# A change to a kernel

A Trainium2 kernel in raw Bass. Each change is traced through the code before it is run; then its result is given, and at the end why.

## The inputs

From the reference program:

~~~python
kernel_name = 'mk_decoder_postln_d1_seqx_r8_5c6ec9'
~~~

The reference program's inputs, by name, type and shape:

~~~text
x: float32 [16, 64, 256]
ctx_1024: float32 [16, 64, 128]
L0_attn_Wq: float32 [256, 256]
L0_attn_Wk: float32 [256, 256]
L0_attn_Wv: float32 [256, 256]
L0_attn_Wo: float32 [256, 256]
L0_attn_Wbeta: float32 [256, 16]
L0_attn_ln_w: float32 [16, 16]
L0_attn_ln_b: float32 [16, 16]
L0_attn_Wg1: float32 [256, 16]
L0_attn_Wg2: float32 [16, 256]
L0_attn_norm_w: float32 [256]
L0_xattn_Wq: float32 [256, 2048]
L0_xattn_Wk: float32 [128, 2048]
L0_xattn_Wv: float32 [128, 2048]
L0_xattn_Wo: float32 [2048, 256]
L0_xattn_gq: float32 [128]
L0_xattn_gk: float32 [128]
L0_ffn_w_gate_up: float32 [1408, 256]
L0_ffn_w_down: float32 [256, 704]
~~~

## The kernel

This version passes the check below. Parts that the changes do not touch are left out, as marked.

~~~python
from contextlib import ExitStack
import concourse.bass as bass
from concourse import mybir
F32 = mybir.dt.float32
BF16 = mybir.dt.bfloat16
ALU = mybir.AluOpType
ACT = mybir.ActivationFunctionType
AX = mybir.AxisListType
P = 128
B, T, D = 16, 64, 256
H, DH, C = 16, 16, 16
NCH = T // C
KT = D // P
XH, XD, CD = 16, 128, 128
FF = 704
NT = B * T // P
CW = KT * B * C
G = KT * B
NW1 = 2 * FF // P
NK2 = (FF + P - 1) // P
FFL = FF - (NK2 - 1) * P
FP = FF // 2
ROUND = 12582912.0
# ... lines 24 to 35 stand in the diff
    with stack:
        slab_words = 53200
        stack.enter_context(nc.sbuf_tensor("slab", [P, slab_words], F32))
        base = nc.sbuf_base - slab_words * 4
        cursor = [0]
        at_of = {}
        def place(name, words, dtype=F32, parts=P, over=None):
            n = words if dtype == F32 else words * 2
            if over:
                at_of[name] = at_of[over]
                return nc.alloc_sbuf_tensor_at(name, [parts, n], dtype, offset=base + at_of[over] * 4)
            at_of[name] = cursor[0]
            t = nc.alloc_sbuf_tensor_at(name, [parts, n], dtype, offset=base + cursor[0] * 4)
            cursor[0] += (words + 7) // 8 * 8
            assert cursor[0] <= slab_words, (name, cursor[0])
            return t
        ident = place("ident", P)
# ... lines 53 to 56 left out
        eps_t = place("eps_t", 8)
        mhalf = place("mhalf", 16)
        gqs = place("gqs", 8)
        gks = place("gks", 8)
        ctx2 = place("ctx2", B * CD)
# ... lines 62 to 67 left out
        ogt = place("ogt", KT * B * T)
        kt_at = cursor[0]
        kt = place("kt", XH * B * T)
        after_kt = cursor[0]
        cursor[0] = kt_at
        w1n = place("w1n", NW1 * D)
        w1q = place("w1q", NW1 * D // 2, BF16)
        w2n = place("w2n", KT * FF)
        xwv = place("xwv", XH * XD)
# ... lines 77 to 102 stand in the diff
        wbg = place("wbg", KT * P)
        wg1 = place("wg1", KT * DH)
        wg2 = place("wg2", D)
# ... lines 106 to 112 stand in the diff
        cursor[0] = chain_at
        khR, xc, sq, xh, gw = (place(n, CW) for n in ("khR", "xc", "sq", "xh", "gw"))
        gx = place("gx", CW, over="sq")
        dd = place("dd", CW, over="khR")
        uR = place("uR", CW, over="sq")
        uT = place("uT", CW, over="xc")
        ubt = place("ubt", 2 * CW, over="xh")
        ub = place("ub", 2 * CW)
        st = place("st", 2 * CW)
        sup = place("sup", CW)
        m1, m2, vs, sdc, rs, rn = (place(n, G) for n in ("m1", "m2", "vs", "sdc", "rs", "rn"))
        qhR, oxc, osq, oR = (place(n, CW) for n in ("qhR", "oxc", "osq", "oR"))
        om, ovs, osd, ors = (place(n, G) for n in ("om", "ovs", "osd", "ors"))
        cursor[0] = max(cursor[0], prelim_end)
# ... lines 127 to 143 stand in the diff
        qjunk = place("qjunk", BANK)
        assert cursor[0] <= at_of["xwk"]
        cxp = place("cxp", XH * P)
        gs, sg, us, hh_ = (place(n, FF) for n in ("gs", "sg", "us", "hh"))
        hq = place("hq", FF // 2, BF16)
        assert cursor[0] <= at_of["qbR"]
        cursor[0] = at_of["qbR"]
        qt = place("qt", XH * P)
        pr = place("pr", 2 * XH * T)
        qraw_ss, rq, mx, sm, rsm = (place(n, XH) for n in ("qss", "rq", "mx", "sm", "rsm"))
        assert cursor[0] <= chain_at
# ... lines 155 to 160 stand in the diff
                sems[name] = stack.enter_context(nc.semaphore(name))
            return sems[name]
        def groups(ap, w):
            return ap.rearrange("p (g w) -> p g w", w=w)
        def spread(ap, n, w):
            return ap.rearrange("p (g o) -> p g o", o=1).broadcast_to([P, n, w])
        def per_feature(ap):
            return ap.rearrange("p (a o w) -> p a o w", o=1, w=32).broadcast_to([P, KT, B // 2, 32])
# ... lines 169 to 181 left out
        for kind, by in (("k", "dve"), ("q", "act"), ("v", "dve")):
# ... lines 183 to 185 left out
        for half in range(2):
# ... lines 187 to 203 left out
        index_of = {(k, key): n for n, (k, key, _) in enumerate(jobs)}
# ... lines 205 to 218 left out
        turn_of = {t[:3]: n for n, t in enumerate(turns)}
        def turn_emptied(kind, i, n=0):
            at = turn_of[(kind, i, n)]
            by = turns[at][3]
            return sem("turn_" + by), sum(1 for t in turns[:at + 1] if t[3] == by)
        tps = []
        for i, cur, prev, last2, last3, nxt, nxt2 in pipeline():
            tps += [("pt", i - 1, 0), ("pt", i - 1, 1)] * prev
            tps += [("qt", i, 0), ("qt", i, 1), ("qt", i, 2)] * cur
            tps += [("xqt", i - 2, 0)] * last2
            tps += [("qt", i, 3)] * cur
# ... lines 230 to 242 stand in the diff
            def load(dst, src, name):
                sp.dma_start(dst, src).then_inc(sem("ld_" + name), 16)
            def load_x():
                flat = x.rearrange("b t d -> (b t) d")
                for half in range(2):
                    load(xn[:, half * 4 * D:(half + 1) * 4 * D].rearrange("p (i d) -> p i d", d=D),
                         flat[half * 512:(half + 1) * 512, :].rearrange("(i p) d -> p i d", p=P), "x")
            load_x()
            for t, w, name in ((wk, Wk, "wk"), (wq, Wq, "wq"), (wv, Wv, "wv"), (wbeta, Wbeta, "wb"), (wg1, Wg1, "wg")):
                load(t[:, :].rearrange("p (k n) -> p k n", k=KT), w.rearrange("(k p) n -> p k n", p=P), name)
            load(w1n[:, :].rearrange("p (k n) -> p k n", n=D), w1_in.rearrange("(k p) n -> p k n", p=P), "w1")
            for t, v in ((wR, ln_w.rearrange("h e -> (h e)")), (bR, ln_b.rearrange("h e -> (h e)")), (nwR, norm_w)):
                for j in range(4):
                    src = v.rearrange("(o a j w) -> o j a w", o=1, j=4, w=32)[:, j]
                    load(t[32 * j:32 * j + 32, :].rearrange("p (a w) -> p a w", w=32), src.broadcast_to([32, KT, 32]), "vec")
            load(w2n[:, :].rearrange("p (k n) -> p k n", n=FF), w2_in.rearrange("(k p) n -> p k n", p=P), "w2")
            for half in range(2):
                load(ctx2[half * T:(half + 1) * T, :].rearrange("p (b c) -> p b c", c=CD), ctx_in.rearrange("b s c -> s b c"), "ctx")
            load(xwv[:, :], XWv, "xwv")
            load(xwo[:, :].rearrange("p (h n) -> p h n", n=D), XWo.rearrange("(h p) n -> p h n", p=XD), "xwo")
            load(xwk[:, :], XWk, "xwk")
# ... lines 264 to 276 stand in the diff
        def _(pe):
            mm = nc.tensor.matmul
            def wait(pair):
                pe.wait_ge(*pair)
            def open_job(kind, *key):
                n = index_of[(kind, key)]
# ... lines 283 to 285 left out
            def done(ins):
                ins.then_inc(sem("job_done"), 1)
            pe.wait_ge(sem("consts"), 2)
# ... lines 289 to 299 left out
            for kind, w in (("k", wk), ("q", wq), ("v", wv)):
                pe.wait_ge(sem("ld_w" + kind), 16)
# ... lines 302 to 321 left out
            pe.wait_ge(sem("ld_ctx"), 32)
# ... lines 323 to 351 left out
            wait(emptied_by(index_of[("xwvt", (3,))]))
# ... lines 353 to 358 left out
            wait(emptied_by(index_of[("s1", (2,))]))
            pe.wait_ge(sem("diag_ready"), 2)
            bk = open_job("s2", 0)
            done(mm(bank(bk, D), ones[:, :], diag[:, 0:D], start=True, stop=True))
            pe.wait_ge(sem("w2q_ready"), 1)
            for n in range(2):
                bk = open_job("w2t", n)
                o = bank(bk).bitcast(BF16)
                for t in range(3):
                    k = n * 3 + t
                    w = P if k < NK2 - 1 else FFL
                    for r in range(KT):
# ... lines 371 to 397 stand in the diff
                        yield g, j, slice(32 * j, 32 * j + 32)
            def scores_ttt(c):
                pe.wait_ge(sem("kb_ready"), c + 1)
                if c >= 1:
                    pe.wait_ge(sem("at_ready"), c)
                for h in range(KT):
                    for g, j, part in tiles(h):
                        col = ((c * G + g) * 2 + 1) * C
                        last = mm(ps[part, 4 * BANK + g * C:4 * BANK + (g + 1) * C], kb[part, g * 32:(g + 1) * 32],
                                  kq[part, col:col + C], start=True, stop=True)
# ... lines 408 to 429 left out
            for c in range(NCH):
                for n in KEY_UNITS[c][:FIRST_UNITS[c]]:
                    key_unit(n)
                if c < NCH - 1:
                    scores_ttt(c + 1)
                for n in KEY_UNITS[c][FIRST_UNITS[c]:EARLY_UNITS[c]]:
                    key_unit(n)
                own_terms(c, 0)
                own_terms(c, 1)
                for n in KEY_UNITS[c][EARLY_UNITS[c]:]:
                    key_unit(n)
# ... lines 441 to 448 stand in the diff
                    wait(turn_emptied(*turns[at - 2][:3]))
                return 6 + at % 2
            def turn_done(ins):
                ins.then_inc(sem("turn_done"), 1)
            def q_quarter(i, qn):
                n = 4 * i + qn
                if qn == 0:
# ... lines 456 to 483 left out
            def scores(i):
                pe.wait_ge(sem("tp_evac"), tp_of[("qt", i, 3)] + 1)
                if i >= 1:
                    pe.wait_ge(sem("s_read"), i)
# ... lines 488 to 493 left out
            def context_sum(i, n):
                b2, odd = n // 2, n % 2
                if n == 0:
                    pe.wait_ge(sem("tp_evac"), tp_of[("pt", i, 1)] + 1)
                bk = open_turn("cp", i, n)
                rows = slice(odd * T, odd * T + T)
# ... lines 500 to 542 left out
            def ttt_out(i):
                bk = open_turn("wo", i)
                for k in range(KT):
                    last = mm(bank(bk, D), ogt[:, k * B * T + i * P:k * B * T + (i + 1) * P], wo[:, k * D:(k + 1) * D],
                              start=k == 0, stop=k == KT - 1)
                turn_done(last)
            def x1_transpose(i):
                pe.wait_ge(sem("x1_ready"), i + 1)
                bk = open_tp("x1t", i, 0)
                for k in range(KT):
                    last = nc.tensor.transpose(bank(bk, P, k * P), xn[:, i * D + k * P:i * D + (k + 1) * P], ident[:, :])
# ... lines 554 to 560 stand in the diff
                if last3:
                    ffn_down(i - 3)
                if cur:
                    q_quarter(i, 1)
# ... lines 565 to 602 left out
        def _(act):
            A = nc.scalar.activation
# ... lines 605 to 607 left out
            def emptied(ins):
                ins.then_inc(sem("prep_act"), 1)
            def job_at(kind, *key):
                n = index_of[(kind, key)]
                act.wait_ge(sem("job_done"), n + 1)
# ... lines 613 to 619 left out
            for hh in range(KT):
                for half in range(2):
                    bk = job_at("q", hh, half)
                    o = kq[:, :].rearrange("p (c a b t s) -> p c a t b s", c=NCH, a=KT, b=B, t=2)
                    for c in range(2):
                        ins = A(o[:, half * 2 + c, hh, 1], bank(bk, CW // 2, c * (CW // 2)).rearrange("p (b s) -> p b s", s=C), ACT.Silu)
                    emptied(ins)
            act.wait_ge(sem("k_sumsq"), 1)
            act.wait_ge(sem("consts"), 2)
            A(sd[:, :], ss[:, :], ACT.Sqrt, bias=eps_t[:, 0:1], scale=1.0).then_inc(sem("k_root"), 1)
# ... lines 630 to 632 left out
            for half in range(2):
                bk = job_at("beta", half)
                A(bgt[:, half * BANK:(half + 1) * BANK], bank(bk), ACT.Copy).then_inc(sem("bg_copied"), 1)
# ... lines 636 to 653 left out
            for n in range(4):
# ... lines 655 to 657 left out
                emptied(A(w1t[:, (k * NW1 + lo) * P:(k * NW1 + hi) * P], bank(bk).bitcast(BF16)[:, 0:(hi - lo) * P], ACT.Copy))
            for n in range(8):
                bk = job_at("mvo", n)
                emptied(A(mvo[:, n * BANK:(n + 1) * BANK], bank(bk), ACT.Copy))
            bk = job_at("s2", 0)
            emptied(A(s2[:, :], bank(bk, D), ACT.Copy))
            bk = job_at("w2t", 0)
            emptied(A(w2t[:, 0:3 * D], bank(bk).bitcast(BF16)[:, 0:3 * D], ACT.Copy))
            bk = job_at("w2t", 1)
# ... lines 667 to 691 stand in the diff
            for c in range(NCH):
                units = KEY_UNITS[c]
                key_unit(units[0])
                if c > 0:
                    root_of(vs, sdc, "vs_ready", c, "sd_ready")
                for n in units[1:EARLY_UNITS[c]]:
                    key_unit(n)
                if c > 0:
                    root_of(ovs, osd, "ovs_ready", 2 * c, "osd_ready")
                for n in units[EARLY_UNITS[c]:]:
# ... lines 702 to 716 stand in the diff
                return 6 + at % 2
            def freed(ins):
                ins.then_inc(sem("turn_act"), 1)
            def q_quarter(i, qn):
                n = 4 * i + qn
# ... lines 722 to 724 left out
                if n >= 2:
                    j, m = (i, qn - 2) if qn >= 2 else (i - 1, qn + 2)
                    act.wait_ge(sem("tp_done"), tp_of[("qt", j, m)] + 1)
                if qn == 0 and i >= 1:
                    act.wait_ge(sem("rq_ready"), i)
                for t in range(4):
                    h = qn * 4 + t
                    A(qjunk[:, t * P:(t + 1) * P], bank(n % 2, P, t * P), ACT.Square, accum_out=qraw_ss[:, h:h + 1])
                A(qtok[:, (n % 2) * BANK:(n % 2 + 1) * BANK], bank(n % 2), ACT.Copy).then_inc(sem("q_evac"), 1)
            def tp_out(kind, i, n=0):
                at = tp_of[(kind, i, n)]
                src = bank(2 + at % 2)
                act.wait_ge(sem("tp_done"), at + 1)
# ... lines 738 to 744 stand in the diff
                    ins = A(xqt[:, :], src.bitcast(BF16)[:, 0:KT * P], ACT.Copy)
                elif kind == "hqt":
                    o = src.bitcast(BF16)
                    A(hqt[:, 0:(NK2 - 1) * P], o[:, 0:(NK2 - 1) * P], ACT.Copy)
                    ins = A(hqt[0:FFL, (NK2 - 1) * P:NK2 * P], o[0:FFL, (NK2 - 1) * P:NK2 * P], ACT.Copy)
                else:
                    if i >= 2:
                        act.wait_ge(sem("q_done"), 4 * (i - 2) + 4)
                    ins = A(x1t[:, (i % 2) * D:(i % 2 + 1) * D], src[:, 0:D], ACT.Copy)
                ins.then_inc(sem("tp_evac"), 1)
            def context_out(i, n):
                b2, odd = n // 2, n % 2
# ... lines 757 to 761 left out
            def exp_p(i):
                act.wait_ge(sem("z_ready"), i + 1)
                z = pr[:, (i % 2) * XH * T:(i % 2 + 1) * XH * T]
                A(z, z, ACT.Exp, scale=XD ** -0.5).then_inc(sem("e_ready"), 1)
# ... lines 766 to 805 left out
        def _(dve):
            V = nc.vector
            steps = [0]
            def step(ins):
                steps[0] += 1
                ins.then_inc(sem("dve_step"), 1)
                dve.wait_ge(sem("dve_step"), steps[0])
            def emptied(ins):
                ins.then_inc(sem("prep_dve"), 1)
            def job_at(kind, *key):
                n = index_of[(kind, key)]
                dve.wait_ge(sem("job_done"), n + 1)
                return n % 8
            ffn_weights = {"w1": (w1n, NW1, D, w1q, slice(0, NW1)), "w2": (w2n, KT, FF, w2q, slice(NW1, NW1 + KT))}
            def weights_scale(name):
                src, n, w, q, at = ffn_weights[name]
# ... lines 822 to 824 left out
                V.reciprocal(winv[:, at], wsc[:, at]).then_inc(sem(name + "_scale"), 1)
            def weights_rounded(name):
                src, n, w, q, at = ffn_weights[name]
                dve.wait_ge(sem(name + "_scaled"), 1)
                V.tensor_scalar(q[:, 0:n * w], src[:, 0:n * w], ROUND, ROUND, ALU.add, ALU.subtract).then_inc(sem(name + "q_ready"), 1)
            dve.wait_ge(sem("ld_wb"), 16)
            dve.wait_ge(sem("ld_wg"), 16)
            for k in range(KT):
                o = wbg[:, k * P:(k + 1) * P].rearrange("p (m r a) -> p m r a", r=DH // KT, a=KT)
                V.tensor_copy(o, wbeta[:, k * H:(k + 1) * H].rearrange("p (a m o) -> p m o a", a=KT, o=1)
                              .broadcast_to([P, H // KT, DH // KT, KT])).then_inc(sem("wbg_ready"), 1)
# ... lines 836 to 844 left out
            dve.wait_ge(sem("mask_parts"), 1)
            V.tensor_reduce(mask_h[:, :], kb[:, 0:P].rearrange("p (j w) -> p w j", w=32), AX.X, ALU.add).then_inc(sem("masks"), 1)
            V.tensor_reduce(tri[:, :], kb[:, P:2 * P].rearrange("p (j w) -> p w j", w=C), AX.X, ALU.add).then_inc(sem("masks"), 1)
# ... lines 848 to 854 left out
            V.tensor_reduce(ss[:, :], groups(tmp1[:, :], DH), AX.X, ALU.add).then_inc(sem("k_sumsq"), 1)
# ... lines 856 to 867 left out
            dve.wait_ge(sem("prep_act"), emptied_by(index_of[("beta", (1,))])[1])
            V.transpose(sgR[:, 0:B * T], tmp1[:, 0:B * T]).then_inc(sem("tmp_free"), 1)
            dve.wait_ge(sem("tmp_free"), 1)
            step(V.tensor_scalar(negeta[:, :].rearrange("p (c a m) -> p c a m", c=NCH, a=KT),
                                 sgR[:, 0:B * T].rearrange("p (c m d) -> p c d m", c=NCH, d=DH)[:, :, 0:KT], -2.0, None, ALU.mult))
            weights_rounded("w1")
            dve.wait_ge(sem("prep_dve"), sum(1 for j in jobs if j[2] == "dve"))
            V.tensor_tensor(pR[:, :], kR[:, :], pR[:, :], ALU.subtract).then_inc(sem("kv_rows"), 1)
            weights_scale("w2")
            dve.wait_ge(sem("prep_act"), emptied_by(index_of[("q", (1, 1))])[1])
            V.transpose(qbR[:, :], kq_g[:, 1]).then_inc(sem("q_rows"), 1)
            dve.wait_ge(sem("prep_act"), emptied_by(index_of[("gate", (1, 1))])[1])
            V.transpose(sgR[:, :], tmp1[:, :]).then_inc(sem("g_rows"), 1)
            weights_rounded("w2")
# ... lines 882 to 887 stand in the diff
            def a_masked(c):
                dve.wait_ge(sem("a_done"), c + 1)
                m = tri[:, :].rearrange("p (o s) -> p o s", o=1).broadcast_to([P, G, C])
                V.tensor_tensor(ak_g[:, :, 0:C], groups(bank(4), C), m, ALU.mult).then_inc(sem("at_ready"), 1)
            def half_bank(h, lo, hi):
                return ps[:, h * B * GW:(h + 1) * B * GW].rearrange("p (g w) -> p g w", w=GW)[:, :, lo:hi]
            def half_of(t, h, w):
                return groups(t[:, h * B * w:(h + 1) * B * w], w)
            def chain(c):
                own = slice(c * CW, (c + 1) * CW)
                ne = negeta[:, c * G:(c + 1) * G]
# ... lines 899 to 906 left out
                else:
# ... lines 908 to 914 left out
                    V.tensor_reduce(vs[:, :], groups(sq[:, :], DH), AX.X, ALU.add).then_inc(sem("vs_ready"), 1)
# ... lines 916 to 931 left out
                for h in range(KT):
# ... lines 933 to 936 left out
                    V.transpose(ub[:, h * CW:(h + 1) * CW], ubt[:, h * CW:(h + 1) * CW]).then_inc(sem("ub_ready"), 1)
            def after_own_terms(c, h):
                dve.wait_ge(sem("mg_done"), 2 * c + h + 1)
                V.transpose(half_of(qhR, h, C), half_bank(h, C, 2 * C)).then_inc(sem("qh_read"), 1)
                if c < NCH - 1:
                    own = slice(h * CW, (h + 1) * CW)
                    dve.wait_ge(sem("qh_read"), 2 * c + h + 1)
                    if c == 0:
                        V.transpose(groups(st[:, own], 32), half_bank(h, 2 * C, GW)).then_inc(sem("s_ready"), 1)
                    else:
                        step(V.transpose(groups(sup[:, :], 32), half_bank(h, 2 * C, GW)))
                        V.tensor_tensor(st[:, own], st[:, own], sup[:, :], ALU.add).then_inc(sem("s_ready"), 1)
                        dve.wait_ge(sem("s_ready"), 2 * c + h + 1)
            def mean_square(x):
                step(V.tensor_tensor(osq[:, :], x, x, ALU.mult))
                V.tensor_reduce(ovs[:, :], groups(osq[:, :], DH), AX.X, ALU.add).then_inc(sem("ovs_ready"), 1)
# ... lines 953 to 958 left out
            def out_a2(c):
                dve.wait_ge(sem("osd_ready"), 2 * c + 1)
                V.reciprocal(ors[:, :], osd[:, :]).then_inc(sem("ors_ready"), 1)
            def out_b(c):
# ... lines 963 to 965 left out
                V.reciprocal(ors[:, :], osd[:, :]).then_inc(sem("ors_ready"), 1)
            def out_c(c):
                dve.wait_ge(sem("og_final"), c + 1)
# ... lines 969 to 974 stand in the diff
                chain(c)
                if c >= 1:
                    out_b(c - 1)
                after_own_terms(c, 0)
                if 1 <= c < NCH - 1:
                    out_c(c - 1)
                after_own_terms(c, 1)
# ... lines 982 to 987 stand in the diff
                out_a2(c)
            own = slice((NCH - 1) * CW, NCH * CW)
            dve.wait_ge(sem("q_bias"), NCH)
            dve.wait_ge(sem("ors_ready"), 2 * NCH - 1)
            step(V.tensor_tensor(groups(oR[:, :], DH), groups(oxc[:, :], DH), spread(ors[:, :], G, DH), ALU.mult))
            step(V.tensor_tensor(chunk4(oR[:, :]), chunk4(oR[:, :]), per_feature(wR[:, :]), ALU.mult))
            step(V.tensor_tensor(oR[:, :], oR[:, :], qbR[:, own], ALU.add))
            V.tensor_tensor(oR[:, :], oR[:, :], sgR[:, own], ALU.mult).then_inc(sem("og_ready"), 1)
            out_b(NCH - 1)
            dve.wait_ge(sem("ors_ready"), 2 * NCH)
            step(V.tensor_tensor(groups(oR[:, :], DH), groups(oR[:, :], DH), spread(ors[:, :], G, DH), ALU.mult))
            V.tensor_tensor(chunk4(oR[:, :]), chunk4(oR[:, :]), per_feature(nwR[:, :]), ALU.mult).then_inc(sem("og_final"), 1)
            out_c(NCH - 1)
            def turn(kind, i, n=0):
                at = turn_of[(kind, i, n)]
                dve.wait_ge(sem("turn_done"), at + 1)
                return 6 + at % 2
            def freed(ins, kind, i, n=0):
                ins.then_inc(sem("turn_dve"), 1)
                dve.wait_ge(*turn_emptied(kind, i, n))
            norms = [0]
            def norm_stats(src):
                step(V.bn_stats(st6[:, 0:6], src))
                V.bn_aggr(mv[:, 0:2], st6[:, 0:6]).then_inc(sem("var_ready"), 1)
# ... lines 1012 to 1023 left out
            def x3_out(t):
# ... lines 1025 to 1027 left out
                if t >= 2:
                    dve.wait_ge(sem("stored%d" % (t % 2)), 16 * (t // 2))
                norm_apply(x3[:, (t % 2) * D:(t % 2 + 1) * D], rr[:, :]).then_inc(sem("x3_ready"), 1)
                dve.wait_ge(sem("x3_ready"), t + 1)
            dve.wait_ge(sem("ld_x"), 64)
            for i, cur, prev, last2, last3, nxt, nxt2 in pipeline():
# ... lines 1034 to 1042 left out
                if last2:
                    t = i - 2
                    sc = sx[:, 8 * (t % 3):8 * (t % 3) + 1]
                    for n in range(2):
# ... lines 1047 to 1049 left out
                        V.tensor_tensor(us[:, n * FP:(n + 1) * FP], bank(bk, FP), s1[:, FF + n * FP:FF + (n + 1) * FP], ALU.mult).then_inc(sem("turn_dve"), 1)
# ... lines 1051 to 1054 left out
                if nxt2:
                    norm_apply(xn[:, (i + 2) * D:(i + 3) * D], rr[:, :]).then_inc(sem("x1_ready"), 1)
                    dve.wait_ge(sem("x1_ready"), i + 3)
                if cur:
# ... lines 1059 to 1070 stand in the diff
                    quantise((gs[:, :], hq[:, :]), hh_[:, :], sh_of(i - 2)).then_inc(sem("hq_ready"), 1)
                    if i == NT + 1:
                        x3_out(i - 3)
                if cur:
                    dve.wait_ge(sem("e_ready"), i + 1)
                    step(V.tensor_reduce(sm[:, :], groups(z, T), AX.X, ALU.add))
                    V.reciprocal(rsm[:, :], sm[:, :]).then_inc(sem("rsm_ready"), 1)
                    if i == 0:
                        dve.wait_ge(sem("rsm_ready"), 1)
                        V.tensor_tensor(groups(z, T), groups(z, T), spread(rsm[:, :], XH, T), ALU.mult).then_inc(sem("p_ready"), 1)
                if prev:
# ... lines 1082 to 1089 left out
                    quantise((qf[:, :], xq[:, :]), xo, sx[:, 8 * (t % 3):8 * (t % 3) + 1]).then_inc(sem("xq_ready"), 1)
        @block.gpsimd
        def _(pool):
            GP = nc.gpsimd
            steps = [0]
            def step(ins):
                steps[0] += 1
                ins.then_inc(sem("pool_step"), 1)
                pool.wait_ge(sem("pool_step"), steps[0])
            GP.memset(wg2[:, :], 0.0).then_inc(sem("wg2_zero"), 1)
            GP.memset(ident[:, :], 0.0)
# ... lines 1101 to 1106 stand in the diff
                                 pattern=[[-1, P]], channel_multiplier=1).then_inc(sem("consts"), 1)
            step(GP.memset(kb[:, 0:2 * P], 1.0))
            o = kb[:, 0:P].rearrange("p (j h s) -> p j h s", j=4, h=2)
            step(GP.affine_select(out=o, in_=o, compare_op=ALU.is_ge, fill=0.0, base=0,
                                  pattern=[[-32, 4], [-16, 2], [0, C]], channel_multiplier=1))
            step(GP.affine_select(out=o, in_=o, compare_op=ALU.is_ge, fill=0.0, base=C - 1,
                                  pattern=[[32, 4], [16, 2], [0, C]], channel_multiplier=-1))
            o = kb[:, P:2 * P].rearrange("p (m c) -> p m c", c=C)
            step(GP.affine_select(out=o, in_=o, compare_op=ALU.is_ge, fill=0.0, base=0,
# ... lines 1116 to 1122 stand in the diff
                if c >= 1:
                    pool.wait_ge(sem("a_done"), c)
                    pool.wait_ge(sem("kbr_ready"), c)
                GP.tensor_tensor(kb[:, :].rearrange("p (g h s) -> p g h s", h=2, s=C), block_of(kq_g[:, 0, c * G:(c + 1) * G]), mask4,
                                 ALU.mult).then_inc(sem("kb_ready"), 1)
            idb = ident[:, :].rearrange("p (o w) -> p o w", o=1)
            pool.wait_ge(sem("w1_scale"), 1)
            GP.tensor_tensor(groups(w1n[:, :], D), groups(w1n[:, :], D), spread(winv[:, 0:NW1], NW1, D), ALU.mult)\
                .then_inc(sem("w1_scaled"), 1)
            GP.tensor_tensor(groups(diag[:, :], P), idb.broadcast_to([P, NW1, P]), spread(wsc[:, 0:NW1], NW1, P), ALU.mult)\
# ... lines 1133 to 1137 left out
            def p_rows(c):
                own = slice(c * CW, (c + 1) * CW)
                step(GP.tensor_tensor(chunk4(pR[:, own]), chunk4(pR[:, own]), per_feature(bR[:, :]), ALU.add))
                GP.tensor_tensor(chunk4(pR[:, own]), chunk4(pR[:, own]), per_feature(wR[:, :]), ALU.mult).then_inc(sem("p_rows"), 1)
            p_rows(0)
            pool.wait_ge(sem("w2_scale"), 1)
            GP.tensor_tensor(groups(w2n[:, :], FF), groups(w2n[:, :], FF), spread(winv[:, NW1:NW1 + KT], KT, FF), ALU.mult)\
                .then_inc(sem("w2_scaled"), 1)
            pool.wait_ge(sem("job_done"), index_of[("s1", (2,))] + 1)
            GP.tensor_tensor(groups(diag[:, 0:D], P), idb.broadcast_to([P, KT, P]), spread(wsc[:, NW1:NW1 + KT], KT, P), ALU.mult)\
                .then_inc(sem("diag_ready"), 1)
            for c in range(1, NCH):
                p_rows(c)
            pool.wait_ge(sem("q_rows"), 1)
# ... lines 1152 to 1165 stand in the diff
                if c == 0:
                    pool.wait_ge(sem("q_bias"), NCH)
                    pool.wait_ge(sem("g_rows"), 1)
                step(GP.tensor_tensor(groups(oR[:, :], DH), groups(oxc[:, :], DH), spread(ors[:, :], G, DH), ALU.mult))
                step(GP.tensor_tensor(chunk4(oR[:, :]), chunk4(oR[:, :]), per_feature(wR[:, :]), ALU.mult))
                step(GP.tensor_tensor(oR[:, :], oR[:, :], qbR[:, own], ALU.add))
                GP.tensor_tensor(oR[:, :], oR[:, :], sgR[:, own], ALU.mult).then_inc(sem("og_ready"), 1)
            def out_scaled(c):
                pool.wait_ge(sem("ors_ready"), 2 * c + 2)
                step(GP.tensor_tensor(groups(oR[:, :], DH), groups(oR[:, :], DH), spread(ors[:, :], G, DH), ALU.mult))
                GP.tensor_tensor(chunk4(oR[:, :]), chunk4(oR[:, :]), per_feature(nwR[:, :]), ALU.mult).then_inc(sem("og_final"), 1)
            for c in range(NCH):
                if c < NCH - 1:
# ... lines 1179 to 1193 stand in the diff
                pool.wait_ge(sem("var_ready"), norms[0])
                step(GP.tensor_scalar(rstd[:, 1:2], mv[:, 1:2], LN_EPS, None, ALU.add))
                GP.tensor_tensor(rstd[:, 0:1], rstd[:, 1:2], mhalf[:, 0:1], ALU.pow).then_inc(sem("rstd_ready"), 1)
            pool.wait_ge(sem("o_feat"), NCH)
            for i, cur, prev, last2, last3, nxt, nxt2 in pipeline():
                if last3:
                    inverse_root()
                if cur:
                    z = pr[:, (i % 2) * XH * T:(i % 2 + 1) * XH * T]
                    pool.wait_ge(sem("q_evac"), 4 * i + 4)
                    step(GP.tensor_scalar(rq[:, :], qraw_ss[:, :], 1.0 / XD, RMS_EPS, ALU.mult, ALU.add))
                    GP.tensor_tensor(rq[:, :], rq[:, :], mhalf[:, :], ALU.pow).then_inc(sem("rq_ready"), 1)
                if nxt2:
# ... lines 1207 to 1213 stand in the diff
                if prev:
                    inverse_root()
_INS = ['x', 'ctx_1024', 'L0_attn_Wq', 'L0_attn_Wk', 'L0_attn_Wv', 'L0_attn_Wo', 'L0_attn_Wbeta', 'L0_attn_ln_w', 'L0_attn_ln_b',
        'L0_attn_Wg1', 'L0_attn_Wg2', 'L0_attn_norm_w', 'L0_xattn_Wq', 'L0_xattn_Wk', 'L0_xattn_Wv', 'L0_xattn_Wo',
        'L0_xattn_gq', 'L0_xattn_gk', 'L0_ffn_w_gate_up', 'L0_ffn_w_down']
_OUTS = [((B, T, D), 'float32')]
def kernel(**inputs):
# ... lines 1221 to 1226 left out
    for name in _INS:
        a = _np.ascontiguousarray(inputs[name])
        arrays[f"in_{name}_dram"] = a
        args.append(nc.dram_tensor(f"in_{name}_dram", a.shape, _mybir.dt.from_np(a.dtype), kind="ExternalInput").ap())
    for i, (shape, dtype) in enumerate(_OUTS):
        dt = _mybir.dt.from_np(_np.dtype(dtype))
        args.append(nc.dram_tensor(f"out_{i}_dram", shape, dt, kind="ExternalOutput").ap())
# ... lines 1234 to 1237 left out
~~~

## The check

Each version is built for the chip and then run in the instruction-level simulator with its race detector on. The run must end, and the outputs must be finite and agree with the reference within bounds. A version can fail by a data race, a semaphore race, a deadlock, NaN or inf, wrong values, a read of memory that it has not written, or a refusal by the build. The simulator fills memory that was never written with NaN and refuses most reads of bytes that still belong to an earlier tile. The race detector takes semaphore waits and drains, with what follows from them, as order. Queue order serves between TensorE's matmuls and transposes, except in the row-tile case below; on another engine it does not order a compute instruction's write after an earlier compute instruction's read, whatever the distance. It also counts as data races, when nothing orders them, two engines on one PSUM bank and 32-partition quadrant, reads included; two matmuls from different row tiles of one tiling mode into one bank and quadrant; and two Pool instructions in which different Q7 cores both read or both write the same 16 partitions, the cores being counted from each operand's start partition. A wait on an engine's compute instruction covers its earlier compute instructions. Most reads of SBUF or PSUM bytes last written under another tensor's name are refused, padding included.

## Change 1, to the kernel above

~~~diff
--- before.py
+++ after.py
@@ -24,12 +24,10 @@
 TTT_EPS, RMS_EPS, LN_EPS, Q_EPS = 1e-6, 1e-5, 1e-5, 1e-8
 BANK = 512
 GW = 2 * C + 32
-KEY_BANKS, KEY_LAG = 3, 3
-NKU = 4 * NT
-KEY_UNITS = [range(0, 6), range(6, 13), range(13, 20), range(20, 28)]
-TAIL_SPLIT = (2, 4)
+NKU = 2 * XH
+KEY_UNITS = [range(0, 9), range(9, 17), range(17, 25), range(25, NKU + 1)]
 FIRST_UNITS = [3, 2, 2, 2]
-EARLY_UNITS = [4, 5, 5, 8]
+EARLY_UNITS = [7, 7, 7, 8]
 def decoder_block(nc, x, ctx_in, Wq, Wk, Wv, Wo, Wbeta, ln_w, ln_b, Wg1, Wg2, norm_w,
                   XWq, XWk, XWv, XWo, gq, gk, w1_in, w2_in, out):
     stack = ExitStack()
@@ -77,26 +75,30 @@
         xwo = place("xwo", XH * D)
         assert cursor[0] <= kt_at + 6 * XH * P
         cursor[0] = kt_at + 6 * XH * P
-        pR = place("pR", NCH * CW)
-        ak = place("ak", G * (C + 32))
+        xt = place("xt", KT * B * T)
+        xwvt = place("xwvt", XH * CD)
         assert cursor[0] <= after_kt
-        cursor[0] = after_kt
+        cursor[0] = after_kt - BANK
+        krow0 = place("krow0", BANK)
+        assert cursor[0] == after_kt
+        ak = place("ak", G * (C + 32), over="ctx2")
         ttt_at = cursor[0]
         kq = place("kq", NCH * G * 2 * C)
         xn = place("xn", NT * D, over="kq")
         xwk = place("xwk", XH * XD)
         ctxt = place("ctxt", B * T)
-        kraw = place("kraw", XH * XD)
-        kss = place("kss", XH)
-        krs = place("krs", XH)
-        junk = place("junk", 2 * P, BF16)
+        krow1 = place("krow1", BANK, over="ctxt")
+        pR = place("pR", NCH * CW)
+        onehot = place("onehot", 64)
+        after_hq = at_of["kq"] + NT * D + 2 * KT * P + 3 * BANK + XH * P + 4 * FF + FF // 2
+        cursor[0] = max(cursor[0], (after_hq + 7) // 8 * 8)
+        kinv = place("kinv", P)
         qbR = place("qbR", NCH * CW)
         sgR = place("sgR", NCH * CW)
         negeta = place("negeta", NCH * G)
         wR, bR, w2R, nwR = (place(n, KT * 32) for n in ("wR", "bR", "w2R", "nwR"))
         chain_at = cursor[0]
         kR = place("kR", NCH * CW)
-        xt = place("xt", KT * B * T, over="kraw")
         tmp1 = place("tmp1", NCH * CW, over="ogt")
         wk, wq, wv = (place(n, KT * D) for n in ("wk", "wq", "wv"))
         wbeta = place("wbeta", KT * H)
@@ -106,7 +108,6 @@
         bgt = place("bgt", B * T)
         ss = place("ss", NCH * G)
         sd = place("sd", NCH * G)
-        xwvt = place("xwvt", XH * CD, over="kraw")
         diag = place("diag", NW1 * P)
         w2q = place("w2q", KT * FF // 2, BF16)
         prelim_end = cursor[0]
@@ -127,17 +128,22 @@
         kb = place("kb", 2 * CW)
         wsc = place("wsc", 16)
         winv = place("winv", 16)
+        ksq = place("ksq", 2 * BANK)
+        cursor[0] = at_of["wR"]
+        rr = place("rr", D)
+        assert cursor[0] <= chain_at
         cursor[0] = chain_at
         xwq = place("xwq", KT * XH * XD)
         assert cursor[0] <= at_of["qhR"]
         late = {}
-        for n, w in (("pt", XH * T), ("x2", 3 * D), ("rr", D), ("st6", 8), ("mv", 8), ("rstd", 8), ("am", 8), ("inv", 8),
+        for n, w in (("pt", XH * T), ("x2", 3 * D), ("st6", 8), ("mv", 8), ("rstd", 8), ("am", 8), ("inv", 8),
                      ("sx", 8 * 3), ("sh", 16), ("qf", D), ("yd", D), ("x3", 2 * D)):
             late[n] = place(n, w)
         xq = place("xq", D // 2, BF16)
         xqt = place("xqt", KT * P // 2, BF16)
         hqt = place("hqt", NK2 * P // 2, BF16)
-        pt, x2, rr, st6, mv, rstd, am, inv, sx, sh, qf, yd, x3 = late.values()
+        rkb = place("rkb", 2 * XH * T)
+        pt, x2, st6, mv, rstd, am, inv, sx, sh, qf, yd, x3 = late.values()
         cursor[0] = at_of["kq"] + NT * D
         x1t = place("x1t", 2 * KT * P)
         qtok = place("qtok", 2 * BANK)
@@ -155,6 +161,8 @@
         ps = stack.enter_context(nc.psum_tensor("ps", [P, 8 * BANK], F32))
         def bank(n, w=BANK, at=0):
             return ps[:, n * BANK + at:n * BANK + at + w]
+        kroot = nc.dram_tensor("kroot", [2, B // 2, XH, T], F32).ap()
+        kscale = nc.dram_tensor("kscale", [B, XH * T], F32).ap()
         sems = {}
         def sem(name):
             if name not in sems:
@@ -230,13 +238,6 @@
             tps += [("x1t", i + 1, 0)] * nxt
             tps += [("hqt", i - 2, 0)] * last2
         tp_of = {t: n for n, t in enumerate(tps)}
-        key_turns = []
-        for n in range(NKU + KEY_LAG):
-            if n < NKU:
-                key_turns.append(("project", n))
-            if n >= KEY_LAG:
-                key_turns.append(("transpose", n - KEY_LAG))
-        key_of = {t: n for n, t in enumerate(key_turns)}
         block = stack.enter_context(nc.Block())
         @block.sync
         def _(sp):
@@ -264,13 +265,46 @@
             load(gks[:, 0:1], gk.rearrange("(p o) -> p o", o=1), "gain")
             load(gqs[:, 0:1], gq.rearrange("(p o) -> p o", o=1), "gain")
             load(wo[:, :].rearrange("p (k n) -> p k n", k=KT), Wo.rearrange("(k p) n -> p k n", p=P), "wo")
+            def roots_to_rows(half):
+                sp.wait_ge(sem("k_rooted"), half + 1)
+                krow = (krow0, krow1)[half]
+                for odd in range(2):
+                    at = 64 * half + 32 * odd
+                    sp.dma_start(kroot[half].rearrange("b (r o) t -> o r b t", o=2)[odd],
+                                 krow[at:at + XH // 2, :].rearrange("p (b t) -> p b t", t=T)).then_inc(sem("k_rows_out"), 16)
+                sp.wait_ge(sem("k_rows_out"), 32 * (half + 1))
+                sp.dma_start(kinv[:, half * T:(half + 1) * T], kroot[half].rearrange("b h t -> (b h) t")).then_inc(sem("k_roots_in"), 16)
+            def scales_out(half):
+                sp.wait_ge(sem("k_inverted"), half + 1)
+                sp.dma_start(kscale[half * B // 2:(half + 1) * B // 2, :].rearrange("b (h t) -> (b h) t", t=T),
+                             kinv[:, half * T:(half + 1) * T]).then_inc(sem("k_scales_out"), 16)
+            def scale_rows(i):
+                sp.wait_ge(sem("k_scales_out"), 16 * (i // 4 + 1))
+                if i >= 2:
+                    sp.wait_ge(sem("s_read"), i - 1)
+                for b2 in range(2):
+                    sp.dma_start(rkb[b2 * T:(b2 + 1) * T, (i % 2) * XH * T:(i % 2 + 1) * XH * T],
+                                 kscale[2 * i + b2:2 * i + b2 + 1, :].broadcast_to([T, XH * T])).then_inc(sem("ld_rkb%d" % (i % 2)), 16)
+            roots_to_rows(0)
+            scales_out(0)
+            roots_to_rows(1)
             sp.wait_ge(sem("mg_done"), 2 * NCH)
+            load(xwq[:, :].rearrange("p (k n) -> p k n", k=KT), XWq.rearrange("(k p) n -> p k n", p=P), "xwq")
             load_x()
-            load(xwq[:, :].rearrange("p (k n) -> p k n", k=KT), XWq.rearrange("(k p) n -> p k n", p=P), "xwq")
+            for half in range(2):
+                load(ctx2[half * T:(half + 1) * T, :].rearrange("p (b c) -> p b c", c=CD), ctx_in.rearrange("b s c -> s b c"), "ctx")
+            sp.wait_ge(sem("k_summed"), NKU)
+            scale_rows(0)
+            scale_rows(1)
+            scales_out(1)
             o = out.rearrange("b t d -> (b t) d")
-            for i in range(NT):
-                sp.wait_ge(sem("x3_ready"), i + 1)
-                sp.dma_start(o[i * P:(i + 1) * P, :], x3[:, (i % 2) * D:(i % 2 + 1) * D]).then_inc(sem("stored%d" % (i % 2)), 16)
+            for i in range(NT + 3):
+                if i >= 3:
+                    t = i - 3
+                    sp.wait_ge(sem("x3_ready"), t + 1)
+                    sp.dma_start(o[t * P:(t + 1) * P, :], x3[:, (t % 2) * D:(t % 2 + 1) * D]).then_inc(sem("stored%d" % (t % 2)), 16)
+                if i + 2 < NT:
+                    scale_rows(i + 2)
             sp.wait_ge(sem("stored0"), 16 * (NT // 2))
             sp.wait_ge(sem("stored1"), 16 * (NT // 2))
         @block.tensor
@@ -371,27 +405,25 @@
                         last = nc.tensor.transpose(o[0:w, (t * KT + r) * P:(t * KT + r + 1) * P],
                                                    w2q[:, r * FF + k * P:r * FF + k * P + w], ident_b[:, :])
                 done(last)
-            def key_bank(kind, n):
-                at = key_of[(kind, n)]
-                if at >= KEY_BANKS:
-                    pe.wait_ge(sem("key_emptied"), at - KEY_BANKS + 1)
-                return 5 + at % KEY_BANKS
+            def key_sum(n):
+                half, h = n // XH, n % XH
+                rows = slice(64 * half + 32 * (h % 2), 64 * half + 32 * (h % 2) + 32)
+                pe.wait_ge(sem("k_squared"), n + 1)
+                at = 31 - h // 2
+                mm(bank(5)[rows, :], onehot[:, at:at + 32], ksq[:, (n % 2) * BANK:(n % 2 + 1) * BANK],
+                   start=h < 2, stop=h >= XH - 2).then_inc(sem("k_summed"), 1)
             def key_unit(n):
                 if n == 0:
                     pe.wait_ge(sem("ld_xwk"), 16)
                 if n < NKU:
-                    i, qn = n // 4, n % 4
-                    bk = key_bank("project", n)
-                    mm(bank(bk), ctxt[:, i * P:(i + 1) * P], xwk[:, qn * BANK:(qn + 1) * BANK], start=True, stop=True)\
+                    half, h = n // XH, n % XH
+                    if n >= 2:
+                        pe.wait_ge(sem("key_emptied"), n - 1)
+                    mm(bank(6 + n % 2), xwk[:, h * XD:(h + 1) * XD], ctxt[:, half * BANK:(half + 1) * BANK], start=True, stop=True)\
                         .then_inc(sem("key_done"), 1)
-                m = n - KEY_LAG
-                if m >= 0:
-                    bk = key_bank("transpose", m)
-                    pe.wait_ge(sem("k_scaled"), m + 1)
-                    for t in range(4):
-                        h = m % 4 * 4 + t
-                        last = nc.tensor.transpose(bank(bk, P, t * P), kraw[:, h * XD:(h + 1) * XD], ident[:, :])
-                    last.then_inc(sem("key_done"), 1)
+                if n >= 2 and n % 2 == 0:
+                    key_sum(n - 2)
+                    key_sum(n - 1)
             def tiles(h):
                 for g in range(h * B, (h + 1) * B):
                     for j in range(4):
@@ -441,8 +473,6 @@
                 if c < NCH - 1:
                     state_products(c + 1, 0)
                     state_products(c + 1, 1)
-            for n in range(KEY_UNITS[-1].stop, NKU + KEY_LAG):
-                key_unit(n)
             def open_turn(kind, i, n=0):
                 at = turn_of[(kind, i, n)]
                 if at >= 2:
@@ -554,7 +584,9 @@
                 last.then_inc(sem("tp_done"), 1)
             pe.wait_ge(sem("o_feat"), NCH)
             pe.wait_ge(sem("ld_wo"), 16)
-            pe.wait_ge(sem("key_emptied"), len(key_turns))
+            pe.wait_ge(sem("key_emptied"), NKU)
+            pe.wait_ge(sem("k_rooted"), 2)
+            pe.wait_ge(sem("ld_ctx"), 64)
             for i, cur, prev, last2, last3, nxt, nxt2 in pipeline():
                 if cur:
                     q_quarter(i, 0)
@@ -667,25 +699,27 @@
             A(w2t[:, 3 * D:5 * D], bank(bk).bitcast(BF16)[:, 0:2 * D], ACT.Copy)
             emptied(A(w2t[0:FFL, 5 * D:6 * D], bank(bk)[0:FFL, :].bitcast(BF16)[:, 2 * D:3 * D], ACT.Copy))
             act.wait_ge(sem("ld_gain"), 32)
-            def key_wait(kind, n):
-                at = key_of[(kind, n)]
-                act.wait_ge(sem("key_done"), at + 1)
-                return 5 + at % KEY_BANKS
+            A(gks[:, 1:2], gks[:, 0:1], ACT.Copy, scale=gqs[:, 0:1]).then_inc(sem("gains"), 1)
+            act.wait_ge(sem("gains"), 1)
+            act.wait_ge(sem("consts"), 2)
+            def key_roots(half):
+                act.wait_ge(sem("k_summed"), (half + 1) * XH)
+                rows = slice(64 * half, 64 * half + 64)
+                A((krow0, krow1)[half][rows, :], bank(5)[rows, :], ACT.Sqrt, bias=eps_t[rows, 1:2], scale=1.0 / XD)\
+                    .then_inc(sem("k_rooted"), 1)
             def key_unit(n):
                 if n < NKU:
-                    bk = key_wait("project", n)
-                    if n >= 1:
-                        act.wait_ge(sem("key_emptied"), key_of[("project", n - 1)] + 1)
-                    if n >= 4:
-                        act.wait_ge(sem("key_done"), key_of[("transpose", n - 4)] + 1)
-                    for t in range(4):
-                        h = n % 4 * 4 + t
-                        A(junk[:, t * P:(t + 1) * P], bank(bk, P, t * P), ACT.Square, accum_out=kss[:, h:h + 1])
-                    A(kraw[:, n % 4 * BANK:(n % 4 + 1) * BANK], bank(bk), ACT.Copy).then_inc(sem("key_emptied"), 1)
-                m = n - KEY_LAG
-                if m >= 0:
-                    bk = key_wait("transpose", m)
-                    A(kt[:, m * BANK:(m + 1) * BANK], bank(bk), ACT.Copy, scale=gks[:, 0:1]).then_inc(sem("key_emptied"), 1)
+                    half, h = n // XH, n % XH
+                    act.wait_ge(sem("key_done"), n + 1)
+                    if n >= 2:
+                        act.wait_ge(sem("k_summed"), n - 1)
+                    A(ksq[:, (n % 2) * BANK:(n % 2 + 1) * BANK], bank(6 + n % 2), ACT.Square).then_inc(sem("k_squared"), 1)
+                    if n == XH + 12:
+                        act.wait_ge(sem("k_rows_out"), 32)
+                    o = kt[:, :].rearrange("p (i h t) -> p h i t", h=XH, t=P)[:, h, half * 4:half * 4 + 4]
+                    A(o, bank(6 + n % 2).rearrange("p (i t) -> p i t", t=P), ACT.Copy, scale=gks[:, 1:2]).then_inc(sem("key_emptied"), 1)
+                if n >= XH and n % XH == 0:
+                    key_roots(n // XH - 1)
             def root_of(vs, out, ready, n, done):
                 act.wait_ge(sem(ready), n)
                 A(out[:, :], vs[:, :], ACT.Sqrt, bias=eps_t[:, 0:1], scale=1.0 / DH).then_inc(sem(done), 1)
@@ -702,15 +736,8 @@
                     key_unit(n)
                 if c < NCH - 1:
                     root_of(ovs, osd, "ovs_ready", 2 * c + 1, "osd_ready")
-            rest = range(KEY_UNITS[-1].stop, NKU + KEY_LAG)
-            for n in rest[:TAIL_SPLIT[0]]:
-                key_unit(n)
             root_of(ovs, osd, "ovs_ready", 2 * NCH - 1, "osd_ready")
-            for n in rest[TAIL_SPLIT[0]:TAIL_SPLIT[1]]:
-                key_unit(n)
             root_of(ovs, osd, "ovs_ready", 2 * NCH, "osd_ready")
-            for n in rest[TAIL_SPLIT[1]:]:
-                key_unit(n)
             def turn(kind, i, n=0):
                 at = turn_of[(kind, i, n)]
                 act.wait_ge(sem("turn_done"), at + 1)
@@ -738,7 +765,7 @@
                 if kind == "qt":
                     if n == 0 and i >= 1:
                         act.wait_ge(sem("sc_done"), i)
-                    ins = A(qt[:, n * BANK:(n + 1) * BANK], src, ACT.Copy, scale=gqs[:, 0:1])
+                    ins = A(qt[:, n * BANK:(n + 1) * BANK], src, ACT.Copy)
                 elif kind == "pt":
                     ins = A(pt[:, n * BANK:(n + 1) * BANK], src, ACT.Copy)
                 elif kind == "xqt":
@@ -882,6 +909,8 @@
             ak_g = groups(ak[:, :], C + 32)
             def kb_rows(c):
                 dve.wait_ge(sem("kb_ready"), c + 1)
+                if c == 0:
+                    dve.wait_ge(sem("job_done"), index_of[("ctxt", (1,))] + 1)
                 if c >= 1:
                     dve.wait_ge(sem("mg_done"), 2 * c)
                 V.transpose(ak_g[:, :, C:C + 32], groups(kb[:, :], 32)).then_inc(sem("kbr_ready"), 1)
@@ -969,6 +998,10 @@
                 o = ogt[:, :].rearrange("p (a b c s) -> p c a b s", a=KT, b=B, c=NCH)[:, c]
                 ins = V.transpose(o, oR[:, :])
                 ins.then_inc(sem("o_feat"), 1)
+            def key_scales(half):
+                dve.wait_ge(sem("k_roots_in"), 16 * (half + 1))
+                own = slice(half * T, (half + 1) * T)
+                V.reciprocal(kinv[:, own], kinv[:, own]).then_inc(sem("k_inverted"), 1)
             kb_rows(0)
             a_masked(0)
             for c in range(NCH):
@@ -982,6 +1015,8 @@
                 if c < NCH - 1:
                     kb_rows(c + 1)
                     a_masked(c + 1)
+                if c >= NCH - 2:
+                    key_scales(c - (NCH - 2))
                 out_a(c)
                 if c == NCH - 1:
                     out_c(c - 1)
@@ -1059,12 +1094,15 @@
                     z = pr[:, (i % 2) * XH * T:(i % 2 + 1) * XH * T]
                     s = ps[:, 4 * BANK:6 * BANK]
                     dve.wait_ge(sem("sc_done"), i + 1)
-                    step(V.tensor_reduce(mx[:, :], groups(s, T), AX.X, ALU.max))
+                    dve.wait_ge(sem("ld_rkb%d" % (i % 2)), 32 * (i // 2 + 1))
                     if i >= 2:
                         dve.wait_ge(sem("tp_done"), tp_of[("pt", i - 2, 1)] + 1)
-                    V.tensor_tensor(groups(z, T), groups(s, T), spread(mx[:, :], XH, T), ALU.subtract).then_inc(sem("s_read"), 1)
+                    V.tensor_tensor(z, s, rkb[:, (i % 2) * XH * T:(i % 2 + 1) * XH * T], ALU.mult).then_inc(sem("s_read"), 1)
+                    dve.wait_ge(sem("s_read"), i + 1)
+                    step(V.tensor_reduce(mx[:, :], groups(z, T), AX.X, ALU.max))
+                    V.tensor_tensor(groups(z, T), groups(z, T), spread(mx[:, :], XH, T), ALU.subtract).then_inc(sem("s_shifted"), 1)
                     if i == 0:
-                        dve.wait_ge(sem("s_read"), 1)
+                        dve.wait_ge(sem("s_shifted"), 1)
                         dve.wait_ge(sem("rq_ready"), 1)
                         V.tensor_tensor(groups(z, T), groups(z, T), spread(rq[:, :], XH, T), ALU.mult).then_inc(sem("z_ready"), 1)
                 if last2:
@@ -1101,6 +1139,7 @@
             GP.memset(ident_b[:, :], 0.0)
             GP.memset(ones[:, :], 1.0)
             GP.memset(mhalf[:, :], -0.5)
+            GP.memset(eps_t[:, 1:2], RMS_EPS)
             step(GP.memset(eps_t[:, 0:1], TTT_EPS))
             for m in (ident, ident_b):
                 GP.affine_select(out=m[:, :], in_=m[:, :], compare_op=ALU.not_equal, fill=1.0, base=0,
@@ -1116,7 +1155,8 @@
                                   pattern=[[-16, 8], [0, C]], channel_multiplier=1))
             step(GP.affine_select(out=o, in_=o, compare_op=ALU.is_ge, fill=0.0, base=0,
                                   pattern=[[16, 8], [1, C]], channel_multiplier=-1))
-            GP.memset(junk[:, 0:1], 0.0).then_inc(sem("mask_parts"), 1)
+            step(GP.memset(onehot[:, :], 0.0))
+            GP.memset(onehot[:, 31:32], 1.0).then_inc(sem("mask_parts"), 1)
             pool.wait_ge(sem("ld_vec"), 16 * 12)
             step(GP.tensor_tensor(w2R[:, :], wR[:, :], wR[:, :], ALU.mult))
             def k_blocks(c):
@@ -1152,14 +1192,6 @@
             for c in range(NCH):
                 own = slice(c * CW, (c + 1) * CW)
                 GP.tensor_tensor(chunk4(qbR[:, own]), chunk4(qbR[:, own]), per_feature(bR[:, :]), ALU.add).then_inc(sem("q_bias"), 1)
-            def k_scale(n):
-                own = slice(n % 4 * BANK, (n % 4 + 1) * BANK)
-                head = slice(n % 4 * 4, (n % 4 + 1) * 4)
-                pool.wait_ge(sem("key_emptied"), key_of[("project", n)] + 1)
-                step(GP.tensor_scalar(krs[:, head], kss[:, head], 1.0 / XD, RMS_EPS, ALU.mult, ALU.add))
-                step(GP.tensor_tensor(krs[:, head], krs[:, head], mhalf[:, 0:4], ALU.pow))
-                GP.tensor_tensor(groups(kraw[:, own], XD), groups(kraw[:, own], XD), spread(krs[:, head], 4, XD), ALU.mult)\
-                    .then_inc(sem("k_scaled"), 1)
             def out_gated(c):
                 own = slice(c * CW, (c + 1) * CW)
                 pool.wait_ge(sem("ors_ready"), 2 * c + 1)
@@ -1179,15 +1211,8 @@
                     k_blocks(c + 1)
                 if c >= 1:
                     out_gated(c - 1)
-                for n in KEY_UNITS[c][:EARLY_UNITS[c]]:
-                    k_scale(n)
                 if c >= 1:
                     out_scaled(c - 1)
-                for n in KEY_UNITS[c][EARLY_UNITS[c]:]:
-                    k_scale(n)
-            rest = range(KEY_UNITS[-1].stop, NKU)
-            for n in rest:
-                k_scale(n)
             norms = [0]
             def inverse_root():
                 norms[0] += 1
@@ -1207,7 +1232,7 @@
                     inverse_root()
                 if cur and i > 0:
                     pool.wait_ge(sem("rq_ready"), i + 1)
-                    pool.wait_ge(sem("s_read"), i + 1)
+                    pool.wait_ge(sem("s_shifted"), i + 1)
                     GP.tensor_tensor(groups(z, T), groups(z, T), spread(rq[:, :], XH, T), ALU.mult).then_inc(sem("z_ready"), 1)
                     pool.wait_ge(sem("rsm_ready"), i + 1)
                     GP.tensor_tensor(groups(z, T), groups(z, T), spread(rsm[:, :], XH, T), ALU.mult).then_inc(sem("p_ready"), 1)
~~~

### Trace

1. The hunks in order.
- Constants: `NKU = 32`, `KEY_UNITS` 0-8, 9-16, 17-24, 25-32, new `EARLY_UNITS`; the tail is gone.
- Layout: `xt`, `xwvt` and `krow0` inside `kt`; `ak` over `ctx2`; `krow1` over `ctxt`; `pR` moved; new `onehot`, `kinv`, `ksq`, `rkb`; `rr` over `wR`..`nwR`.
- DRAM: `kroot`, `kscale`. The `key_turns` list is removed.
- SP: root and scale DMAs, `ctx2` reload, `scale_rows`.
- PE: transposed projection into banks 6 and 7, `key_sum` into bank 5, new waits before the pipeline.
- ACT: `gains`, squares, `key_roots`, strided `kt` write, tail removed, `qt` unscaled.
- DVE: a wait in `kb_rows`, `key_scales`, the score multiply by `rkb`, `s_shifted`.
- Pool: `eps_t[:, 1:2]`, `onehot`, `k_scale` removed, wait renamed to `s_shifted`.

2. Arithmetic of `key_sum`. Column 31 of `onehot` is 1. With `at = 31 - h//2`, the one falls in weight column `h//2`; h=0 takes 31:63, h=15 takes 24:56, all inside 64. The output is 32 partitions at 0, 32, 64 or 96. `start=h < 2` is the first matmul of each quadrant. The Trainium skill (PSUM) says the clear covers the bank and the quadrants written, so the other quadrants keep their sums. Rows 8 to 31 of each quadrant get zeros, so the 64-row Sqrt reads only written values.

3. Units on PE and ACT. n=0: bank 6; n=1: bank 7; n=2 waits `key_emptied` 1, writes bank 6, then sums 0 and 1 wait `k_squared` 1 and 2. ACT unit 2 waits `key_done` 3 and `k_summed` 1 before overwriting `ksq` half 0, which sum 0 read. n=16: PE sums 14 and 15, so `k_summed` reaches 16 and `key_roots(0)` proceeds. n=32: no projection; sums 30 and 31, then `key_roots(1)`. `k_summed` ends at 32 = NKU. During `key_roots(0)` PE may start half 1 in bank 5, but in partitions 64-127 against a read of 0-63: different quadrants. No bank conflict.

4. Does the interleaving deadlock? c=1: PE does 9 and 10; unit 10 needs unit 9 squared, which ACT does before `root_of(vs...)`. Units 11-15 need ACT 10-14, behind only `vs_ready` 1, whose state products and scores were issued in trip 0. Unit 16 after the own terms needs ACT 15, which is early. c=3: PE issues 25-32 before `own_terms`; ACT does 26-32 before waiting `ovs_ready` 6. ACT 28 waits `k_rows_out` 32, which SP issues after `k_rooted` 1. DVE `key_scales(0)` at c=2 needs `k_roots_in` 16, the same chain. SP `roots_to_rows(1)` waits behind `k_inverted` 1, from that DVE call, then `k_rooted` 2; DVE `key_scales(1)` follows. No cycle.

5. Is `krow0` overwritten early? It is the last 512 words of `kt`, offsets 15872-16383, that is i=7, h=12..15. Only units 28-31 write there; `if n == XH + 12` waits for 32 on `k_rows_out` before the `kt` write. The read is closed. `krow1` covers `ctxt[0:512]`, read only by half-0 projections and written after `k_summed` 32.

6. The other overlaps in `kt`. `xt` at 12288-14335 and `xwvt` at 14336-16383 are matmul operands of the preparation jobs. `w1n` and `w2n` are now overwritten from unit 0, but DVE's rounding feeds `w2q_ready` and PE's w2t jobs, which ACT awaited in `job_at("w2t", 1)`. Closed.

7. `ak` over `ctx2`: 1536 words in 2048. First write `kb_rows(0)` waits the last ctxt job. `ctx2` is reloaded after `mg_done` 8, the last own terms; PE waits `ld_ctx` 64 before the pipeline, so the bytes again carry the name `ctx2`. The wait for 32 on that semaphore precedes the reload causally, so no semaphore race.

8. `rkb` position. From `chain_at`: 4096 (`xwq`) + 2896 (`pt` to `x3`) + 128 + 128 + 384 = 7632, ending 9680. The preparation ends at 7552; `kb` 7552-8575, `wsc`, `winv` to 8607, `ksq` 8608-9631. So `rkb` covers most of `kb` and all of `ksq`. SP waits `mg_done` 8 (readers of `kb`) and `sp.wait_ge(sem("k_summed"), NKU)` (readers of `ksq`) first. Closed.

9. Space. `kinv` begins at max(kq+9280, kq+9312) = kq+9312; `hq` ends at 2048+512+1536+2048+2816+352 = 9312, so that assertion holds. `chain_at` is kq+9312+128+4096+128+256 = kq+13920, and `rkb` ends at kq+23600. The start of `kq` depends on places left out (lines 53-56, 62-67). It must be at most 29600. The printed ones give 128+8+16+8+8+2048+2048+16384 = 20648. Sizes inferred from use for the rest (`w1t` 1408, `w2t` 768, `mvo` 4096, `s1` 1408, `s2` 256, `wo` 512, `ones` 128, `ident_b` 64, masks 48) add 8688, giving 29336 and an end of 52936 words = 211744 bytes, under 53200 words = 212800 bytes. The margin is 1056 bytes and rests partly on inferred sizes.

10. `rr` over the four vectors: 4*64 = 256 words, ending at `chain_at`. Pool's last read of `nwR` is `out_scaled(2)`; DVE waits `og_final` 3 in `out_c(2)`. Its own last reads precede the `og_final` 4 wait. `q_bias` covers `bR`. Closed.

11. Later scratch over moved buffers. `gs` at kq+6144 covers `krow1`; DVE saw `k_roots_in` 32, which follows `k_rows_out` 64, before the pipeline. `sg`, `us` and `hh` cover the rest of `ctxt` and `pR`, and `hq` covers `onehot`; all are first used at i=2, after `z_ready` or PE results carry DVE's and PE's earlier reads.

12. Root layout. Partition 64*half+32*odd+r holds h=2r+odd. The view `b (r o) t -> o r b t` stores it as [b, h, t]; reading `(b h) t` gives 128 rows by 64. `kscale` rows are h-major then t, matching scores of 16 groups of 64. `scale_rows(i)` gives rows b2*64.. batch 2i+b2; i=0..3 need 16, i=4..7 need 32. Every DRAM read waits for the full count of its writer, as the Trainium skill (DMA) requires.

13. `rkb` reuse. i=2 waits `s_read` 1, after the multiply of i=0. DVE at i=0 waits `ld_rkb0` 32, at i=2 waits 64, last i=7 waits `ld_rkb1` 128. SP issues rkb 5 after `x3_ready` 1, a tile three trips behind; rkb 7 after `x3_ready` 3. DVE needs them at trips 5 and 7, so no cycle.

14. The DVE writes `mx` at trip i+1: is the read of `mx` at trip i ordered? PE's `s_read` wait now covers only the multiply. The subtraction raises `s_shifted`; Pool waits it, then `z_ready`, ACT `e_ready`, and DVE waits `e_ready` i+1 in the same trip. For i=0 DVE waits `s_shifted` itself. Closed. The multiply has one PSUM input, which is legal, and `z` is read only after `s_read` i+1.

15. Values and first writes. `gks[:, 1:2]` is gk*gq and is awaited through `gains`; `qt` drops gq, so the product is unchanged. Sqrt with scale 1/128 and RMS_EPS, then a reciprocal, equals the old power. `eps_t[:, 1:2]` is written before the `consts` increments. `onehot` is zeroed with a step, then its column set, long before `kb_ready` and `diag_ready`, which PE awaits. PE waits `key_emptied` 32 and `k_rooted` 2 before reusing banks 5-7.

16. Weighing. No printed line yields a fault. The riskiest new access is the `kt` write over `krow0` at unit 28, closed by `act.wait_ge(sem("k_rows_out"), 32)`. What remains is the narrow slab margin and waits on omitted lines. The forecast is a pass.

Verdict before the run: it passes the check (chance of passing: 82 in 100).

### Result

The version passed the check. It also gave the right result on a Trainium2 chip.

## Why change 1 passed

A near version deadlocked:

~~~text
DeadlockException: Deadlock detected!
simulate(): machine quiescent with 34 timeline(s) still parked — deadlock:
  core 0 I-1455: parked on SemWait { wait: SyncWait { sync_type: semaphore, id: 142, ant_name: Some("key_emptied"), wait_mode: sem_ge_imm, wait_value: Some(17), wait_reg: None }, receive_overhead_ns: 29 }
  core 0 I-203: parked on SemWait { wait: SyncWait { sync_type: semaphore, id: 115, ant_name: Some("k_rooted"), wait_mode: sem_ge_imm, wait_value: Some(1), wait_reg: None }, receive_overhead_ns: 0 }
[cut]
~~~

From that version to this one:

~~~diff
--- before.py
+++ after.py
@@ -715,5 +715,5 @@
                         act.wait_ge(sem("k_summed"), n - 1)
                     A(ksq[:, (n % 2) * BANK:(n % 2 + 1) * BANK], bank(6 + n % 2), ACT.Square).then_inc(sem("k_squared"), 1)
-                    if n == XH:
+                    if n == XH + 12:
                         act.wait_ge(sem("k_rows_out"), 32)
                     o = kt[:, :].rearrange("p (i h t) -> p h i t", h=XH, t=P)[:, h, half * 4:half * 4 + 4]
~~~

The riskiest point is the lifetime of `krow0`. `cursor[0] = after_kt - BANK` places it on the last 512 words of `kt`, which are i=7, h=12 to 15. Only units 28 to 31 write there, and SP must first copy the roots out.

The line that differs is the condition on `act.wait_ge(sem("k_rows_out"), 32)`. In the near version it stood at `if n == XH:`, inside unit 16 and ahead of that unit's `key_emptied` increment. The end of the same call runs `key_roots(n // XH - 1)`, the only source of `k_rooted` 1. SP's `roots_to_rows(0)` waits for that value before it issues the DMAs that raise `k_rows_out`. ACT thus waited for something that only its own later instruction could start.

The message, as printed, names two dependants. I-203 is parked on `k_rooted` 1, which is SP's wait. I-1455 is parked on `key_emptied` 17, which is `n - 1` for PE's unit 18. ACT's own wait is cut off, so its position is likely, from the code.

At `XH + 12` the wait comes after `key_roots(0)` and still before unit 28's write. The rule comes from the code: a wait must not precede, on its own queue, the instruction that leads to its increment. The chip run of the passing version gave the right result. The near version on a chip: not run.

The trace in hindsight. The forecast was right. Step 4 decided it, with step 5: "ACT 28 waits k_rows_out 32, which SP issues after k_rooted 1", and the overlap is only i=7, h=12 to 15. It did not spell out that `key_roots(0)` stands in ACT's unit 16.

Step 4 is false in "Units 11-15 need ACT 10-14": the highest need is ACT 13, since `key_sum(13)` takes unit 13's square and unit 15 waits `key_emptied` 14. Step 11 is false in "sg, us and hh cover the rest of ctxt and pR": `hh` ends at kq+8960 and `pR` at kq+9216, so `hq` covers its last 256 words. Step 6 is false in that `w2n` is overwritten from unit 0: `w2n` fills words 4224 to 5631 of `kt`, and unit 0 writes words 4096 to 4223 there, which are `w1q`, so unit 1 is the first to touch `w2n`.

Step 9 rested on guessed sizes; the accepted build settles that doubt. Steps 6 and 11 leaned partly on left-out lines.

To carry over. When a buffer is laid over the tail of a larger one and a wait guards the overwrite, find the first trip that really touches those bytes. Then check that on the waiting engine's own queue the instruction that starts the awaited chain comes before the wait.
